# A change to a kernel

A Trainium2 kernel in raw Bass. Each change is traced through the code before it is run; then its result is given, and at the end why.

## The inputs

From the reference program:

~~~python
kernel_name = 'mk_sandwich_d1_jaxref_r8_e04fa8'
_drawn_inputs = setup_inputs
def setup_inputs(seed: int=0):
    np.random.seed(seed)
    _w = jnp.asarray
    def _L0_attn_setup():
        import jax, jax.numpy as jnp
        import numpy as np
        DIM = 256
        HIDDEN = 256
        HEADS = 4
        HD = HIDDEN // HEADS
        EPS = 1e-06
        BATCH = 4
        SEQ = 256
        key = jax.random.key(seed)
        k0, k1, k2, k3 = jax.random.split(key, 4)
        s = 0.02
        x = jax.random.normal(k0, (BATCH, SEQ, DIM), dtype=jnp.float32)
        W_in = jax.random.normal(k1, (HIDDEN, DIM), dtype=jnp.float32) * s
        W_gate = jax.random.normal(k2, (4 * HIDDEN, HIDDEN), dtype=jnp.float32) * s
        b_gate = jnp.zeros((4 * HIDDEN,), dtype=jnp.float32)
        rms_w = jnp.ones((HD,), dtype=jnp.float32)
        W_out = jax.random.normal(k3, (DIM, HIDDEN), dtype=jnp.float32) * s
        return {'x': x, 'W_in': W_in, 'W_gate': W_gate, 'b_gate': b_gate, 'rms_w': rms_w, 'W_out': W_out}
    _L0_attn_in = _L0_attn_setup()
    def _L0_ffn_setup():
        import jax, jax.numpy as jnp
        import numpy as np
        ALPHA = 1.702
        LIMIT = 7.0
        TOP_K = 4
        B, S, H = (1, 128, 256)
        E, D = (16, 256)
        key = jax.random.key(seed)
        ks = jax.random.split(key, 7)
        s = 0.02
        return {'hidden_states': jax.random.normal(ks[0], (B, S, H), dtype=jnp.float32), 'router_weight': jax.random.normal(ks[1], (E, H), dtype=jnp.float32) * s, 'router_bias': jax.random.normal(ks[2], (E,), dtype=jnp.float32) * s, 'gate_up_proj': jax.random.normal(ks[3], (E, H, 2 * D), dtype=jnp.float32) * s, 'gate_up_proj_bias': jax.random.normal(ks[4], (E, 2 * D), dtype=jnp.float32) * s, 'down_proj': jax.random.normal(ks[5], (E, D, H), dtype=jnp.float32) * s, 'down_proj_bias': jax.random.normal(ks[6], (E, H), dtype=jnp.float32) * s}
    _L0_ffn_in = _L0_ffn_setup()
    _d = {'L0_attn_x': _L0_attn_in['x'], 'L0_attn_W_in': _L0_attn_in['W_in'], 'L0_attn_W_gate': _L0_attn_in['W_gate'], 'L0_attn_b_gate': _L0_attn_in['b_gate'], 'L0_attn_rms_w': _L0_attn_in['rms_w'], 'L0_attn_W_out': _L0_attn_in['W_out'], 'L0_ffn_router_weight': _L0_ffn_in['router_weight'], 'L0_ffn_router_bias': _L0_ffn_in['router_bias'], 'L0_ffn_gate_up_proj': _L0_ffn_in['gate_up_proj'], 'L0_ffn_gate_up_proj_bias': _L0_ffn_in['gate_up_proj_bias'], 'L0_ffn_down_proj': _L0_ffn_in['down_proj'], 'L0_ffn_down_proj_bias': _L0_ffn_in['down_proj_bias']}
    _x0 = _d['L0_attn_x']
    _d['L0_attn_x'] = jax.random.normal(jax.random.fold_in(jax.random.key(seed), 1), (16, 256, 256), dtype=_x0.dtype)
    del _x0
    return _d
def setup_inputs(seed=0):
    import zlib
    import numpy as np
    out = dict(_drawn_inputs(seed))
    spreads = {'L0_attn_b_gate': (0.0, 0.1), 'L0_attn_rms_w': (1.0, 0.2)}
    factors = {}
    for name, (base, spread) in spreads.items():
        noise = np.random.default_rng([zlib.crc32(name.encode()), seed]).standard_normal(out[name].shape)
        drawn = base * np.exp(spread * noise) if base else spread * noise
        out[name] = jnp.asarray(drawn.astype(out[name].dtype))
    for name, factor in factors.items():
        out[name] = (out[name] * factor).astype(out[name].dtype)
    return out
~~~

## The kernel

This version passes the check below. Parts that the changes do not touch are left out, as marked.

~~~python
import concourse.bass as bass
from concourse import mybir
from contextlib import ExitStack
import math
import numpy as np
P = 128
BATCH, SEQ, DIM = 16, 256, 256
TOKENS = BATCH * SEQ
HEADS, HD = 4, 64
PAIRS = 2
KT = DIM // P
BLK = 512
BT = BLK // P
NBLK = TOKENS // BLK
NTILE = TOKENS // P
GATES = 4 * DIM
CHUNKS = GATES // P
E, TOPK, FF = 16, 4, 256
ROW = DIM + 2 * E
REGION = TOKENS + P
PAD0 = E * REGION
ZROWS = TOKENS * TOPK
TILES = (ZROWS + E * (P - 1)) // P
UN = 8
YU = 12
ARENA = 15136
MU = 16
NB = 3
NX = 3
A_LAG, D_LAG = 3, 4
HELD = 12
EARLY = 64
AHEAD = 8
PADS_AT = 40
EARLY_AT = 4
COUNT_AT = 27
HEAD = 24
SOLO_ACT, SOLO_Y = 12, 18
LATE = TILES - EARLY
SPARE = TILES - ZROWS // P
LIMIT, ALPHA = 7.0, 1.702
GLU_TOP = LIMIT * (1.0 + math.tanh(LIMIT * ALPHA / 2))
EXP_LOW = 40
LN_EPS, RMS_EPS = 1e-5, 1e-6
MAGIC = float(0x5F1FFFF9)
ROOT_A, ROOT_B = 0.375 * 0.703952253, 0.375 * 0.703952253 * 2.38924456
SUMS = 2
LANES = 3
BATCHES = ((0, 1, 2, 3), (4, 5, 6), (7,))
PART = 1024
PARTS_GU, PARTS_DN = E * KT * 2 * FF // PART, E * KT * DIM // PART
PARTS = PARTS_GU + PARTS_DN
GU0 = PARTS_DN + 1
SLOTS = PARTS + 2
XRING = 5
CONV_DN = ((1, 6), (1, 7), (2, 2), (2, 5), (2, 6), (3, 2), (3, 5), (3, 6))
CONV_GU = ((4, 2), (4, 5), (4, 6), (5, 2), (5, 5), (5, 6), (6, 2), (6, 5), (6, 6), (7, 2), (7, 5), (7, 6),
           (8, 0), (8, 1), (8, 2), (8, 3))
SQUARE_AT = ((0, 6), (0, 7), (0, 7), (1, 0), (1, 1), (1, 2), (1, 3), (1, 3), (1, 5), (1, 5), (1, 5), (1, 6), (1, 7), (1, 7),
             (2, 0), (2, 2), (2, 5), (2, 5), (2, 6), (2, 7), (3, 0), (3, 5), (3, 5), (3, 6))
X_BITS, A_BITS = 11, 9
C_IDENT, C_HALF, C_IOTA, C_BASE, C_DEST, C_SEL = 0, 128, 130, 146, 162, 178
C_PAD = C_SEL + 8 * P
C_SPARE = C_PAD + 2 * E
C_LEN = C_SPARE + 2 * SPARE
DUMP0 = TOKENS
B_TRI, B_ONE = 0, 128
B_LEN = 256
# ... lines 69 to 88 left out
    def __init__(self, eng, sem):
        self.eng, self.sem, self.n = eng, sem, 0
    def __call__(self, ins, apart=False):
        ins.then_inc(self.sem, 1)
        self.n += 1
        self.eng.wait_ge(self.sem, self.n)
        if apart:
            self.eng.nop(nofuse=True)
    def send(self, ins):
        ins.then_inc(self.sem, 1)
        self.n += 1
        return self.n
    def wait(self, count):
        self.eng.wait_ge(self.sem, count)
def build(nc, x, w_in, w_gate, b_gate, rms_w, w_out, w_router, b_router, w_gu, b_gu, w_dn, b_dn,
# ... lines 104 to 106 left out
    ALU = mybir.AluOpType
    ACT = mybir.ActivationFunctionType
    AX = mybir.AxisListType.X
    ds = bass.ds
    ctx = ExitStack()
    with ctx:
        def sb(name, shape, dt=f32):
            return ctx.enter_context(nc.sbuf_tensor(name, shape, dt))
        def sem(name):
            return ctx.enter_context(nc.semaphore(name))
        routed = nc.dram_tensor("routed", [PAD0 + SPARE * P, ROW], f32, kind="Internal").ap()
        neg_mem = nc.dram_tensor("neg_mem", [E, 2 * FF], f32, kind="Internal").ap()
        bias_mem = nc.dram_tensor("bias_mem", [E, 2 * FF], f32, kind="Internal").ap()
        routed16 = routed.bitcast(f16)
        pairs = routed.rearrange("r (c two) -> (r c) two", two=2)
        sums = [nc.dram_tensor(f"sums{a}", [TOKENS + (E + SPARE) * P, DIM], f32, kind="Internal").ap() for a in range(SUMS)]
        X = sb("X", [P, XRING * BT, DIM])
        W = sb("W", [P, SLOTS * PART])
        K = sb("K", [P, C_LEN])
        KB = sb("KB", [P, B_LEN], bf16)
# ... lines 127 to 136 left out
        PS = ctx.enter_context(nc.psum_tensor("PS", [P, 8, 512], f32))
# ... lines 138 to 143 left out
        def cut(n, parts=P):
            lo = at[0]
            at[0] += n
            assert at[0] <= ARENA
            return arena[0:parts, lo:lo + n]
# ... lines 149 to 187 left out
        def tiny(n, dt=f32, parts=P):
            lo = sat[0]
            sat[0] += n
            assert sat[0] <= 1024
            v = small[0:parts, lo:lo + n]
            return v if dt == f32 else v.bitcast(dt)
        bG = tiny(CHUNKS)
        rmsw = tiny(1)
        r_sub = tiny(E)
# ... lines 197 to 232 left out
        before = sb("before", [P, E], bf16)
# ... lines 234 to 247 left out
        xn_ready, xT_mm, xT_ready = sem("xn_ready"), sem("xT_mm"), sem("xT_ready")
        gate_mm, gate_act, f_ready = sem("gate_mm"), sem("gate_act"), sem("f_ready")
        u_ready = sem("u_ready")
        cell_ready, csq_ready, ms_mm = sem("cell_ready"), sem("csq_ready"), sem("ms_mm")
        rms_ready, rT_mm, rT_ready, rb_mm = sem("rms_ready"), sem("rT_mm"), sem("rT_ready"), sem("rb_mm")
        cn_ready, tanh_ready, h_ready = sem("cn_ready"), sem("tanh_ready"), sem("h_ready")
        y_mm, r2_ready, yn_ready = sem("y_mm"), sem("r2_ready"), sem("yn_ready")
        r1_ready, r3_ready = sem("r1_ready"), sem("r3_ready")
        x2_ready, x2T_mm, x2T_ready = sem("x2_ready"), sem("x2T_mm"), sem("x2T_ready")
        log_mm, wdiff, wexp_ready = sem("log_mm"), sem("wdiff"), sem("wexp_ready")
        chosen_ready, rank_mm, before_ready = sem("chosen_ready"), sem("rank_mm"), sem("before_ready")
        slot_ready = sem("slot_ready")
        rows_sent = [sem(f"rows_sent{b}") for b in range(LANES)]
        v_link = sem("v_link")
        cnt_mm, cols_ready = sem("cnt_mm"), sem("cols_ready")
        tab_mm, tab_ready, pad_sent = sem("tab_mm"), sem("tab_ready"), sem("pad_sent")
        x_in = [sem(f"x_in{u}") for u in range(UN)]
        x_mm, xq_ready, ident16_ready = sem("x_mm"), sem("xq_ready"), sem("ident16_ready")
        meta_in = [sem(f"meta_in{u}") for u in range(MU)]
        gu_mm = sem("gu_mm")
        sg_ready, act_ready = sem("sg_ready"), sem("act_ready")
        aT_mm, ah_ready, al_ready, y2_mm = sem("aT_mm"), sem("ah_ready"), sem("al_ready"), sem("y2_mm")
        y2_ready = sem("y2_ready")
        y_sent = [sem(f"y_sent{u}") for u in range(YU)]
        z2_in = [sem(f"z2_in{n}") for n in range(NBLK)]
        zero_ready, zero_sent, x1_sent = sem("zero_ready"), sem("zero_sent"), sem("x1_sent")
        sT_mm, sT_ready = sem("sT_mm"), sem("sT_ready")
        bias_mm, t_ready, rz_ready, yz_ready = sem("bias_mm"), sem("t_ready"), sem("rz_ready"), sem("yz_ready")
        out_sent = sem("out_sent")
        shift_ready, last_ready, last_sent = sem("shift_ready"), sem("last_ready"), sem("last_sent")
        block = ctx.enter_context(nc.Block())
        x_v = x.rearrange("(n p) d -> p n d", p=P)
        out_v = out.rearrange("(n p) d -> p n d", p=P)
        def steps(step):
            for s in range(NBLK + 1):
                step(s)
        def block_x(b):
            return X[:, BT * (b % XRING):BT * (b % XRING + 1), :]
        def order(n):
            return PARTS_GU + n if n < PARTS_DN else n - PARTS_DN
        def place(c):
            return c - PARTS_GU if c >= PARTS_GU else GU0 + c
        def held(table, top, eng, first, n):
            _, values = nc.values_load_multi_w_load_instructions(
                table[0:1, ds(first, n)], engines=[eng], min_val=0, max_val=top,
                skip_runtime_bounds_check_because="the table holds counts, capped at the last spare tile")
            return values
        def part(j):
            return (0, j, EARLY - j) if j < EARLY else (1, j - EARLY, TILES - j)
        def acc_bank(j):
            return j % 3 if j < HEAD else j % 2 if j < EARLY else (j - EARLY + 2) % 3
        def x2T_bank(t, k):
            return k if t < NBLK - 1 else 5 + 2 * k
        def rows_landed(eng, blocks):
            for lane in range(LANES):
                eng.wait_ge(rows_sent[lane], 16 * len(range(lane, BT * TOPK * blocks, LANES)))
        def act_bank(t):
            return 4 if t < SOLO_ACT else 4 + t % 2
        def y_bank(t):
            return 6 if t < SOLO_Y else 6 + t % 2
        def tiles(step, eng=None, name=None):
            known = []
            for j in range(TILES + D_LAG):
                if name and j + 2 >= len(known) and len(known) < TILES:
                    h, at, left = part(len(known))
                    if at == 0:
                        eng.wait_ge(tab_ready, h + 1)
                    known += held(tab_e[h], E - 1, name, at, min(HELD, left))
                if name:
                    step(j, known[j] if j < TILES else None, known[j - D_LAG] if j >= D_LAG else None)
                else:
                    step(j)
        def source(c):
            return W[:, (place(c) + 1) * PART:(place(c) + 2) * PART]
        def halves(c):
            both = W16[:, place(c) * 2 * PART:(place(c) + 1) * 2 * PART].rearrange(
                "p (e h x) -> p h e x", e=2 if c >= PARTS_GU else 1, h=2)
            return both[:, 0, :, :], both[:, 1, :, :]
        def on(s0, lag):
            return 0 <= s0 - lag < NBLK
        @block.sync
        def _(sp):
            sp.sem_inc(squared, 1)
            sp.sem_inc(y2_ready, 2)
            def load_x(b):
                sp.dma_start(block_x(b), x_v[:, BT * b:BT * (b + 1), :]).then_inc(blk_in[b], 16)
            sp.dma_start(WiT, w_in).then_inc(s_gate, 16)
            sp.dma_start(WgT, w_gate).then_inc(s_gate, 16)
            load_x(0)
            sp.dma_start(K[:, :], cst).then_inc(s_const, 16)
            load_x(1)
            sp.dma_start(KBf, cstb).then_inc(s_const, 16)
            sp.dma_start(WoT, w_out).then_inc(s_w, 16)
            sp.dma_start(WrT[:, 0, :], w_router[:, 0, :]).then_inc(s_w, 16)
            sp.dma_start(WrT[0:P - 1, 1, :], w_router[0:P - 1, 1, :]).then_inc(s_w, 16)
            sp.dma_start(WrT[P - 1:P, 1, :], b_router[P - 1:P, :]).then_inc(s_w, 16)
            sp.dma_start(bG, b_gate).then_inc(s_w, 16)
            sp.dma_start(rmsw, rms_w).then_inc(s_w, 16)
            sp.dma_start(brow, b_gu).then_inc(s_w, 16)
            sp.dma_start(nrow, last_rows.rearrange("o e x -> (o e) x")).then_inc(nrow_in, 16)
            sp.dma_start(r_sub, w_router[P - 1:P, KT - 1, :].to_broadcast([P, E])).then_inc(s_w, 16)
            for b in range(2, XRING):
                load_x(b)
            for c in range(0, PARTS_DN, 2):
                sp.dma_start(W[:, (c + 1) * PART:(c + 3) * PART], w_dn[:, c * PART:(c + 2) * PART]).then_inc(s_down, 16)
            for c in range(0, PARTS_GU, 2):
                sp.dma_start(W[:, (GU0 + 1 + c) * PART:(GU0 + 3 + c) * PART],
                             w_gu[:, c * PART:(c + 2) * PART]).then_inc(s_moe[c // 2], 16)
            sp.dma_start(Bdn[:, :], b_dn).then_inc(s_bdn, 16)
            sp.wait_ge(brow_ready, 1)
            sp.dma_start(bias_mem, brow).then_inc(bias_out, 16)
            sp.wait_ge(nrow_ready, 1)
            sp.dma_start(neg_mem, nrow).then_inc(nrow_out, 16)
            def store_x1(t):
                sp.wait_ge(r3_ready, t + 1)
                sp.dma_start(out_v[:, BT * t:BT * (t + 1), :], block_x(t)).then_inc(x1_sent, 16)
            def ring_x(b):
                store_x1(b - XRING)
                sp.wait_ge(x1_sent, 16 * (b - XRING + 1))
                sp.wait_ge(x2_ready, b - XRING + 1)
                load_x(b)
            ring_x(XRING)
            sp.wait_ge(zero_ready, 1)
            for a in range(SUMS):
                sp.dma_start(sums[a][0:TOKENS, :].rearrange("(n p) d -> p n d", p=P),
                             zero[:, :].unsqueeze(1).to_broadcast([P, NTILE, DIM])).then_inc(zero_sent, 16)
            ring_x(XRING + 1)
            sp.wait_ge(minus_done, 16 * E)
            sp.wait_ge(bias_out, 16)
            sp.dma_start(W[P - 1:P, (GU0 + 1) * PART:(GU0 + 1 + PARTS_GU) * PART]
                         .rearrange("o (e k x) -> o e k x", e=E, k=KT)[:, :, KT - 1, :],
                         bias_mem.rearrange("(o e) x -> o e x", o=1)).then_inc(bias_in, 16)
            for b in range(XRING + 2, NBLK):
                ring_x(b)
            spare = routed[PAD0:PAD0 + SPARE * P, :].rearrange("(k p) d -> p k d", p=P)
            sp.dma_start(spare[:, :, 0:ROW - 2], K[:, C_PAD - DIM:C_SPARE - 2].unsqueeze(1).to_broadcast([P, SPARE, ROW - 2])).then_inc(pad_sent, 16)
            sp.dma_start(spare[:, :, ROW - 2:ROW], K[:, C_SPARE:C_LEN].rearrange("p (k d) -> p k d", d=2)).then_inc(pad_sent, 16)
            for t in range(NBLK - XRING, NBLK - 1):
                store_x1(t)
            def pad(e):
                if e == 0:
                    sp.wait_ge(tab_ready, 2)
                first = held(tab_pad, E * REGION - P, mybir.EngineType.SP, e, 1)
                sp.dma_start(routed[ds(first[0], P), :], K[:, C_PAD - DIM:C_SPARE]).then_inc(pad_sent, 16)
            sp.wait_ge(gate_mm, NBLK * CHUNKS)
            rows_at, pairs_at = [], []
            for j in range(TILES):
                h, at, left = part(j)
                if at == 0:
                    sp.wait_ge(tab_ready, h + 1)
                    if h:
                        sp.wait_ge(pad_sent, 16 * (E + 2))
                    rows_landed(sp, NBLK if h else EARLY_AT + 1)
                if len(rows_at) == j:
                    top = PAD0 + (SPARE - 1) * P
                    rows_at += held(tab_row[h], top, mybir.EngineType.SP, at, min(HELD, left))
                    pairs_at += held(tab_m[h], top * (ROW // 2) + DIM // 2 + E - 1, mybir.EngineType.SP, at, min(HELD, left))
                u = j % UN
                if j >= UN:
                    sp.wait_ge(x_mm, j + 1 - UN)
                sp.dma_start(xrow[u], routed16[ds(rows_at[j], P), 0:2 * DIM]).then_inc(x_in[u], 16)
                if j >= MU:
                    sp.wait_ge(y_sent[(j - MU) % YU], 16 * ((j - MU) // YU + 1))
                sp.dma_start(meta[j % MU], pairs[ds(pairs_at[j], P, ROW // 2), :]).then_inc(meta_in[j % MU], 16)
                if 0 <= j - PADS_AT < E:
                    pad(j - PADS_AT)
            for u in range(YU):
                sp.wait_ge(y_sent[u], 16 * len(range(u, TILES, YU)))
            for g in range(NBLK):
                sp.dma_start(z[g], sums[0][BLK * g:BLK * (g + 1), :].rearrange("(u p) d -> p u d", p=P)).then_inc(blk_in[g], 16)
                sp.dma_start(z2[g], sums[1][BLK * g:BLK * (g + 1), :].rearrange("(u p) d -> p u d", p=P)).then_inc(z2_in[g], 16)
            g = NBLK - 1
            for h in range(2):
                sp.wait_ge(last_ready, h + 1)
                sp.dma_start(out_v[:, BT * g + 2 * h:BT * g + 2 * h + 2, :],
                             z[g][:, 2 * h:2 * h + 2, :]).then_inc(last_sent, 16)
            sp.wait_ge(out_sent, 16 * (NBLK - 1))
            sp.wait_ge(last_sent, 32)
        @block.tensor
        def _(pe):
            mm = nc.tensor.matmul
            pe.wait_ge(s_gate, 16 * 2)
            for n in range(2):
                for m in range(KT):
                    for k in range(KT):
                        last = mm(PS[:, 2 * n + m, :], WiT[:, k, m * P:(m + 1) * P],
                                  WgT[:, k, n * 512:(n + 1) * 512], start=(k == 0), stop=(k == KT - 1))
                    last.then_inc(wc_mm, 1)
            def keep_busy(count, bank):
                for _ in range(count):
                    mm(PS[:, bank, 0:B_LEN], triB, KB[:, :], start=True, stop=True)
            def transposes_x(t):
                pe.wait_ge(xn_ready, t + 1)
                for k in range(KT):
                    for j in range(BT):
                        last = nc.tensor.transpose(PS[:, k, j * P:(j + 1) * P], xn[:, j, k * P:(k + 1) * P], ident)
                    last.then_inc(xT_mm, 1)
            def gates(t, c):
                if t or c >= 2:
                    pe.wait_ge(gate_act, 8 * t + (c - 1))
                for k in range(KT):
                    if c == 0:
                        pe.wait_ge(xT_ready, 2 * t + (k + 1))
                    last = mm(PS[:, 2 + c % 2, :], WcT[:, k, c * P:(c + 1) * P], xT[:, k, :],
                              start=(k == 0), stop=(k == KT - 1))
                last.then_inc(gate_mm, 1)
            def mean_square(t):
                if t < 1:
                    keep_busy(8, 6)
                pe.wait_ge(csq_ready, t + 1)
                for j in range(BT):
                    for q in range(PAIRS):
                        last = mm(PS[:, 6, HEADS * j + 2 * q:HEADS * j + 2 * q + 2], csq[:, q, j * P:(j + 1) * P],
                                  K[:, C_HALF:C_HALF + 2], start=True, stop=True)
                last.then_inc(ms_mm, 1)
            def rms_transpose(t):
                pe.wait_ge(rms_ready, t + 1)
                nc.tensor.transpose(PS[0:BT * HEADS, 6, P:2 * P], rs[:, BT:BT + BT * HEADS], ident).then_inc(rT_mm, 1)
            def rms_spread(t):
                if t:
                    pe.wait_ge(yn_ready, t)
                if t < 1:
                    keep_busy(6, 4)
                pe.wait_ge(rT_ready, t + 1)
                for q in range(PAIRS):
                    for j in range(BT):
                        lo = C_SEL + (j * PAIRS + q) * P
                        last = mm(PS[:, 4 + q, j * P:(j + 1) * P], K[0:BT * HEADS, lo:lo + P], rT,
                                  start=True, stop=True)
                last.then_inc(rb_mm, 1)
            def out_product(t):
                pe.wait_ge(h_ready, t + 1)
                for j in range(BT):
                    for q in range(PAIRS):
                        last = mm(PS[:, 4 + j // 2, (j % 2) * DIM:(j % 2 + 1) * DIM], hT[:, q, j * P:(j + 1) * P],
                                  WoT[:, q, :], start=(q == 0), stop=(q == PAIRS - 1))
                last.then_inc(y_mm, 1)
            def transposes_x2(t):
                pe.wait_ge(x2_ready, t + 1)
                for k in range(KT):
                    if t == NBLK - 1 and k:
                        pe.wait_ge(slot_ready, t)
                    for j in range(BT):
                        last = nc.tensor.transpose(PS[:, x2T_bank(t, k), j * P:(j + 1) * P], x2[:, j, k * P:(k + 1) * P], ident)
                    last.then_inc(x2T_mm, 1)
            def logits(t):
                if t:
                    pe.wait_ge(slot_ready, t)
                if t == 0:
                    pe.wait_ge(wr_ready, 2)
                    pe.wait_ge(scale_ready, 1)
                pe.wait_ge(x2T_ready, 2 * t + 2)
                for j in range(BT):
                    for k in range(KT):
                        last = mm(logit[:, j, :], x2T[:, k, j * P:(j + 1) * P], WrT[:, k, :],
                                  start=(k == 0), stop=(k == KT - 1))
                last.then_inc(log_mm, 1)
            def ranks(t):
                pe.wait_ge(chosen_ready, t + 1)
                pe.wait_ge(before_ready, t + 1)
                R = PS[:, 7, 256:256 + BT * E].rearrange("p (j e) -> p j e", e=E)
                if t == EARLY_AT:
                    mm(PS[:, 7, 448:448 + E], oneB, before[:, :], start=True, stop=False)
                    mm(PS[:, 7, 448:448 + E], oneB, chosen[:, 0, :], start=False, stop=False)
                    for j in range(1, BT):
                        mm(PS[:, 7, 448:448 + E], oneB, chosen[:, j, :], start=False, stop=(j == BT - 1))
                mm(R, triB, chosen[:, :, :], start=True, stop=False)
                mm(R, oneB, before[:, :].unsqueeze(1).to_broadcast([P, BT, E]), start=False, stop=False)
                for j in range(BT - 1):
                    last = mm(R[:, j + 1:BT, :], oneB,
                              chosen[:, j:j + 1, :].to_broadcast([P, BT - 1 - j, E]),
                              start=False, stop=(j == BT - 2))
                last.then_inc(rank_mm, 1)
            def peaks(n):
                pe.wait_ge(peak_ready, n + 1)
                nc.tensor.transpose(PS[:, 7, 320:320 + P], spread, ident).then_inc(peak_mm, 1)
            def table_rows(h):
                pe.wait_ge(cols_ready, h + 1)
                n = LATE if h else EARLY
                for i in range(2):
                    last = mm(PS[0:1, 2, P + i * P:P + i * P + n], cols[:, i:i + 1], K[:, C_IDENT:C_IDENT + n],
                              start=True, stop=True)
                last.then_inc(tab_mm, 1)
            def step(s):
                new, mid, old = on(s, 0), on(s, 1), on(s, 2)
                for c in range(CHUNKS):
                    if (s, c) == (NBLK, 3):
                        table_rows(0)
                    if c == CHUNKS - 1 and on(s, -1):
                        transposes_x(s + 1)
                    if s == 1 and new and c == 0:
                        keep_busy(6, 6)
                    if new:
                        gates(s, c)
                    if c == 2 and mid:
                        mean_square(s - 1)
                    if (s, c) in ((1, 6), (4, 0)):
                        peaks(s // 4)
                    if c == 3 and mid:
                        rms_transpose(s - 1)
                    if c == 4 and mid:
                        rms_spread(s - 1)
                    if c == 4 and old:
                        transposes_x2(s - 2)
                    if s < NBLK:
                        if c == 5 and old:
                            logits(s - 2)
                        if c == 5 and mid:
                            out_product(s - 1)
                        if c == CHUNKS - 1 and old:
                            ranks(s - 2)
                            keep_busy(4, 6)
                if s == NBLK:
                    logits(NBLK - 2)
                    out_product(NBLK - 1)
            pe.wait_ge(s_const, 32)
            pe.wait_ge(s_w, 16 * 8)
            pe.wait_ge(wc_copy, 2)
            transposes_x(0)
            pe.wait_ge(kb_ready, 1)
            pe.wait_ge(wc_copy, 4)
            steps(step)
            pe.wait_ge(low_done, PARTS)
            def row_transposes(j):
                pe.wait_ge(x_in[j % UN], 16 * (j // UN + 1))
                if j >= 1:
                    pe.wait_ge(xq_ready, j)
                for k in range(2 * KT):
                    last = nc.tensor.transpose(xT16[:, k * P:(k + 1) * P], xrow[j % UN][:, k * P:(k + 1) * P], ident16[:, :])
                last.then_inc(x_mm, 1)
            def gate_up(j, e):
                acc = PS[:, acc_bank(j), :]
                pe.wait_ge(xq_ready, j + 1)
                if HEAD + 2 <= j < EARLY:
                    pe.wait_ge(act_ready, j - 1)
                w = W16[:, ds(e * (2 * PART) + GU0 * 2 * PART, 2 * PART)]
                for k in range(KT):
                    hi, lo = [w[:, h * PART + k * 2 * FF:h * PART + (k + 1) * 2 * FF] for h in range(2)]
                    mm(acc, xq[j % NX][:, k, :], hi, start=(k == 0), stop=False)
                    mm(acc, xq[j % NX][:, k, :], lo, start=False, stop=False)
                    last = mm(acc, xq[j % NX][:, KT + k, :], hi, start=False, stop=(k == KT - 1))
                last.then_inc(gu_mm, 1)
            def act_transposes(j):
                pe.wait_ge(act_ready, j + 1)
                if j == 0:
                    pe.wait_ge(yn_ready, NBLK)
                elif j <= SOLO_ACT:
                    pe.wait_ge(al_ready, j)
                elif j == SOLO_ACT + 1:
                    pe.wait_ge(x2T_ready, KT * NBLK)
                for k in range(KT):
                    last = nc.tensor.transpose(PS[:, act_bank(j), k * P:(k + 1) * P],
                                               act_[j % NB][:, k * P:(k + 1) * P], ident)
                last.then_inc(aT_mm, 1)
            def down(j, e):
                pe.wait_ge(y2_ready, j + (2 if j <= SOLO_Y else 1))
                if j == SOLO_Y + 1:
                    pe.wait_ge(slot_ready, NBLK)
                pe.wait_ge(ah_ready, j + 1)
                pe.wait_ge(al_ready, j + 1)
                acc = PS[:, y_bank(j), 0:DIM]
                w = W16[:, ds(e * PART, PART)]
                for k in range(KT):
                    hi, lo = [w[:, h * PART // 2 + k * DIM:h * PART // 2 + (k + 1) * DIM] for h in range(2)]
                    mm(acc, ah[j % 2][:, k, :], hi, start=(k == 0), stop=False)
                    mm(acc, ah[j % 2][:, k, :], lo, start=False, stop=False)
                    last = mm(acc, al[j % 2][:, k, :], hi, start=False, stop=(k == KT - 1))
                last.then_inc(y2_mm, 1)
            def tile_step(j, new, old):
                if j + 1 < TILES:
                    row_transposes(j + 1)
                if 0 <= j - A_LAG < TILES:
                    act_transposes(j - A_LAG)
                if j >= D_LAG:
                    down(j - D_LAG, old)
                if j < TILES:
                    gate_up(j, new)
                if j == 0:
                    ranks(NBLK - 2)
                if j == 11:
                    transposes_x2(NBLK - 1)
                if j == 13:
                    logits(NBLK - 1)
                if j == 16:
                    ranks(NBLK - 1)
                if j == COUNT_AT:
                    pe.wait_ge(before_ready, NBLK + 1)
                    mm(PS[:, 2, 0:E], oneB, before[:, :], start=True, stop=True).then_inc(cnt_mm, 1)
                if j == COUNT_AT + 3:
                    table_rows(1)
            pe.wait_ge(ident16_ready, 1)
            pe.wait_ge(gate_act, CHUNKS * NBLK)
            row_transposes(0)
            tiles(tile_step, pe, mybir.EngineType.PE)
            def transpose_weights(g):
                if g >= 2:
                    pe.wait_ge(sT_ready, g - 1)
                for u in range(BT):
                    last = nc.tensor.transpose(PS[0:E, 6 + g % 2, u * P:(u + 1) * P], Wd[:, BT * g + u, :], ident)
                last.then_inc(sT_mm, 1)
            def biases(g):
                pe.wait_ge(sT_ready, g + 1)
                if g >= 3:
                    pe.wait_ge(t_ready, g - 2)
                for u in range(BT):
                    last = mm(PS[:, 2 * (g % 3) + u // 2, (u % 2) * DIM:(u % 2 + 1) * DIM],
                              sT[g][:, u * P:(u + 1) * P], Bdn[:, :], start=True, stop=True)
                last.then_inc(bias_mm, 1)
            pe.wait_ge(y2_ready, TILES + 2)
            pe.wait_ge(s_bdn, 16)
            for g in range(NBLK):
                transpose_weights(g)
            for g in range(NBLK):
                biases(g)
        @block.scalar
        def _(act):
            def copy(o, i, **kw):
                return nc.scalar.activation(o, i, ACT.Copy, **kw)
            def evac_wc(n, m):
                act.wait_ge(wc_mm, 2 * n + m + 1)
                copy(WcT[:, m, n * 512:(n + 1) * 512], PS[:, 2 * n + m, :]).then_inc(wc_copy, 1)
            def evac_x(t):
                for k in range(KT):
                    act.wait_ge(xT_mm, 2 * t + (k + 1))
                    copy(xT[:, k, :], PS[:, k, :]).then_inc(xT_ready, 1)
            def gate_chunk(t, c):
                kind, q = c // 2, c % 2
                if c == 0 and t >= 1:
                    act.wait_ge(u_ready, t)
                if c == 2 and t >= 1:
                    act.wait_ge(cell_ready, t)
                if c == 6 and t >= 2:
                    act.wait_ge(h_ready, t - 1)
                act.wait_ge(gate_mm, 8 * t + (c + 1))
                nc.scalar.activation((g_c, g_i, g_f, g_o[t % 2])[kind][:, q, :], PS[:, 2 + c % 2, :],
                                     ACT.Exp if kind == 1 else ACT.Tanh, bias=bG[:, c:c + 1],
                                     scale=1.0 if kind < 2 else 0.5).then_inc(gate_act, 1)
                if c == 5:
                    act.wait_ge(gate_act, 8 * t + 6)
                    copy(g_f, g_f, bias=0.5, scale=0.5).then_inc(f_ready, 1)
            def norm_x(t, lo, hi):
                for j in range(lo, hi):
                    n = slice(BT * t + j, BT * t + j + 1)
                    last = nc.scalar.activation(xn[:, j, :], block_x(t)[:, j, :], ACT.Identity,
                                                bias=mr1[:, n], scale=r1[:, n])
                if hi == BT:
                    last.then_inc(xn_ready, 1)
            def norm_x1(t):
                act.wait_ge(r3_ready, t + 1)
                if t:
                    act.wait_ge(lo_ready, t)
                for j in range(BT):
                    last = nc.scalar.activation(x2[:, j, 0:DIM - 1], block_x(t)[:, j, 0:DIM - 1],
                                                ACT.Identity, bias=mr3[:, j:j + 1], scale=rs[:, j:j + 1])
                last.then_inc(x2_ready, 1)
            def row_high(t):
                if t < 2:
                    act.wait_ge((bias_out, nrow_out)[t], 16)
                act.wait_ge(x2_ready, t + 1)
                if t >= 2:
                    rows_landed(act, t - 1)
                copy(rows16[t % 2][:, :, 0:DIM], x2, scale=float(2 ** X_BITS)).then_inc(hi_ready, 1)
            def square(t):
                act.wait_ge(cell_ready, t + 1)
                if t:
                    act.wait_ge(y_mm, t)
                nc.scalar.activation(csq, cell, ACT.Square).then_inc(csq_ready, 1)
            def rms_row(t):
                act.wait_ge(rT_mm, t + 1)
                copy(rT, PS[0:BT * HEADS, 6, P:2 * P]).then_inc(rT_ready, 1)
            def tanh_c(t):
                act.wait_ge(cn_ready, t + 1)
                nc.scalar.activation(cn, cn, ACT.Tanh, scale=rmsw).then_inc(tanh_ready, 1)
            def norm_y(t):
                act.wait_ge(r2_ready, t + 1)
                if t:
                    act.wait_ge(log_mm, t)
                for j in range(BT):
                    last = nc.scalar.activation(yn[:, j, :], PS[:, 4 + j // 2, (j % 2) * DIM:(j % 2 + 1) * DIM],
                                                ACT.Identity, bias=mr2[:, j:j + 1], scale=r2[:, j:j + 1])
                last.then_inc(yn_ready, 1)
            def evac_x2(t):
                for k in range(KT):
                    act.wait_ge(x2T_mm, 2 * t + (k + 1))
                    copy(x2T[:, k, :], PS[:, x2T_bank(t, k), :]).then_inc(x2T_ready, 1)
            def weights_exp(t):
                act.wait_ge(wdiff, t + 1)
                nc.scalar.activation(wexp, wexp, ACT.Exp).then_inc(wexp_ready, 1)
            def squares(n):
                c = order(n)
                if c == PARTS_GU:
                    act.wait_ge(s_down, 16 * PARTS_DN // 2)
                if c < PARTS_GU and c % 2 == 0:
                    act.wait_ge(s_moe[c // 2], 16)
                act.wait_ge(squared, n + 1)
                nc.scalar.activation(junk, source(c), ACT.Square, accum_out=ssq[:, c:c + 1]).then_inc(squared, 1)
            def high(n):
                c = order(n)
                if n == 0:
                    act.wait_ge(scale_ready, 1)
                if n == PARTS_DN:
                    act.wait_ge(scale_ready, 2)
                    act.wait_ge(bias_in, 16)
                if n:
                    act.wait_ge(low_done, n)
                hi, lo = halves(c)
                nc.scalar.activation(hi, source(c).rearrange("p (e x) -> p e x", e=2 if c >= PARTS_GU else 1), ACT.Copy,
                                     scale=w_scale[c >= PARTS_GU]).then_inc(high_done, 1)
            def weight_work(s, c):
                for n, at in enumerate(SQUARE_AT):
                    if at == (s, c):
                        squares(n)
                for n, at in enumerate(CONV_DN + CONV_GU):
                    if at == (s, c):
                        high(n)
            def step(s):
                mid, old = on(s, 1), on(s, 2)
                for c in range(CHUNKS):
                    if c == 5 and old:
                        evac_x2(s - 2)
                    if c == 5 and mid:
                        tanh_c(s - 1)
                    if c == CHUNKS - 1 and on(s, -1):
                        act.wait_ge(gate_mm, 8 * s + 8)
                        evac_x(s + 1)
# ... lines 773 to 814 left out
            def evac_row(j):
                act.wait_ge(x_mm, j + 1)
                if j >= NX:
                    act.wait_ge(gu_mm, j + 1 - NX)
                copy(xq[j % NX].rearrange("p k t -> p (k t)"), xT16).then_inc(xq_ready, 1)
# ... lines 820 to 851 left out
            def evac_weights(g):
                act.wait_ge(sT_mm, g + 1)
                copy(sT[g], PS[0:E, 6 + g % 2, :]).then_inc(sT_ready, 1)
            def batch_of(g):
                b = [g in groups for groups in BATCHES].index(True)
                return b, BT * (g - BATCHES[b][0])
            def shift_last(g):
                b, m = batch_of(g)
                act.wait_ge(rz_ready, b + 1)
                for u in range(BT):
                    nc.scalar.activation(block_x(g)[:, u, :], block_x(g)[:, u, :], ACT.Identity,
                                         bias=mr4[b % 2][:, m + u:m + u + 1]).then_inc(shift_ready, 1)
            def norm_z(g):
                b, m = batch_of(g)
                act.wait_ge(rz_ready, b + 1)
                n = b % 2
                for u in range(BT):
                    last = nc.scalar.activation(z[g][:, u, :], z[g][:, u, :], ACT.Identity,
                                                bias=mr4[n][:, m + u:m + u + 1], scale=r4[n][:, m + u:m + u + 1])
                last.then_inc(yz_ready, 1)
# ... lines 872 to 877 left out
        def _(pool):
            def wait(s, n):
                pool.wait_ge(s, n)
                if not isinstance(n, int):
                    pool.nop(nofuse=True)
            def scatter(t):
                b = t % 2
                pool.wait_ge(slot_ready, t + 1)
                pool.wait_ge(lo_ready, t + 1)
                for jk in range(BT * TOPK if t < NBLK - 2 else AHEAD):
                    n = BT * TOPK * t + jk
                    lane = n % LANES
                    if n >= LANES:
                        pool.wait_ge(rows_sent[lane], 16 * (n // LANES))
                    idx = slot[b][:, jk:jk + 1].bitcast(u32)
                    pool.indirect_dma_start(routed, bass.IndirectOffsetOnAxis(ap=idx, axis=0),
                                            rows[b][:, jk // TOPK, :], None).then_inc(rows_sent[lane], 16)
# ... lines 895 to 904 left out
            def late_row(n):
                t, jk = divmod(BT * TOPK * (NBLK - 2) + AHEAD + n, BT * TOPK)
                if jk == 0:
                    pool.wait_ge(slot_ready, t + 1)
                    pool.wait_ge(lo_ready, t + 1)
                idx = slot[t % 2][:, jk:jk + 1].bitcast(u32)
                pool.indirect_dma_start(routed, bass.IndirectOffsetOnAxis(ap=idx, axis=0),
                                        rows[t % 2][:, jk // TOPK, :], None).then_inc(rows_sent[(BT * TOPK * t + jk) % LANES], 16)
# ... lines 913 to 929 left out
        def _(dve):
            v = nc.vector
            L = Link(dve, v_link)
            def newton(w, o, last=None):
                a, b, y, s = na[:, 0:w], nb_[:, 0:w], ny[:, 0:w], nv[:, 0:w]
                L(v.tensor_scalar(y.bitcast(i32), s.bitcast(i32), -0.5, MAGIC, ALU.mult, ALU.add))
                L(v.tensor_tensor(a, y, y, ALU.mult))
                L(v.scalar_tensor_tensor(b, a, -ROOT_A, s, ALU.mult, ALU.mult))
                L(v.scalar_tensor_tensor(y, b, ROOT_B, y, ALU.add, ALU.mult))
                L(v.tensor_tensor(a, y, y, ALU.mult))
                L(v.scalar_tensor_tensor(b, a, 64.0 / 9, s, ALU.mult, ALU.mult))
                L(v.scalar_tensor_tensor(a, b, -10.0 / 3, b, ALU.add, ALU.mult))
                (last or L)(v.scalar_tensor_tensor(o, a, 5.0, y, ALU.add, ALU.mult))
# ... lines 943 to 945 left out
            def stats_x(b):
                for j in range(BT):
                    last = v.bn_stats(st2[:, j, :], block_x(b)[:, j, :])
                L(last, True)
                for j in range(BT):
                    last = v.bn_aggr(mv1[:, BT * b + j, :], st2[:, j, :])
                L(last)
            def norms_x(lo, hi):
                L(v.tensor_scalar(nv[:, 0:hi - lo], mv1[:, lo:hi, 1], LN_EPS, None, ALU.add))
                newton(hi - lo, r1[:, lo:hi])
                v.scalar_tensor_tensor(mr1[:, lo:hi], mv1[:, lo:hi, 0], -1.0, r1[:, lo:hi], ALU.mult,
                                       ALU.mult).then_inc(r1_ready, 1)
# ... lines 958 to 977 left out
            def scan(t):
                dve.wait_ge(gate_act, 8 * t + 4)
                L(v.tensor_tensor(g_i, g_i, g_c, ALU.mult))
                dve.sem_inc(u_ready, 1)
                dve.wait_ge(f_ready, t + 1)
                for q in range(PAIRS):
                    for b in range(BLK // SEQ):
                        w = slice(b * SEQ, (b + 1) * SEQ)
                        last = v.tensor_tensor_scan(cell[:, q, w], g_f[:, q, w], g_i[:, q, w], 0.0,
                                                    ALU.mult, ALU.add)
                last.then_inc(cell_ready, 1)
            def stats(src, mv, eps):
                dve.nop(nofuse=True)
                for j in range(BT):
                    last = v.bn_stats(st2[:, j, :], src(j))
                L(last, True)
                for j in range(BT):
                    last = v.bn_aggr(mv[:, j, :], st2[:, j, :])
                L(last)
                L(v.tensor_scalar(nv[:, 0:BT], mv[:, :, 1], eps, None, ALU.add))
            def residual(t):
                dve.wait_ge(yn_ready, t + 1)
                L(v.tensor_tensor(block_x(t), block_x(t), yn, ALU.add))
                stats(lambda j: block_x(t)[:, j, :], mv3, LN_EPS)
# ... lines 1002 to 1011 left out
                    def done(ins):
                        ins.then_inc(rms_ready, 1)
                        dve.wait_ge(rms_ready, t + 1)
# ... lines 1015 to 1024 left out
            def y_stats(t):
                dve.wait_ge(y_mm, t + 1)
                stats(lambda j: PS[:, 4 + j // 2, (j % 2) * DIM:(j % 2 + 1) * DIM], mv2, 4 * LN_EPS)
            def y_norm(done=r2_ready):
                a, b, y, x = na[:, 0:BT], nb_[:, 0:BT], ny[:, 0:BT], nv[:, 0:BT]
                L(v.tensor_scalar(y.bitcast(i32), x.bitcast(i32), -0.5, MAGIC, ALU.mult, ALU.add))
                L(v.tensor_tensor(a, y, y, ALU.mult))
                L(v.scalar_tensor_tensor(b, a, -ROOT_A, x, ALU.mult, ALU.mult))
                L(v.scalar_tensor_tensor(y, b, ROOT_B, y, ALU.add, ALU.mult))
                L(v.tensor_tensor(a, y, y, ALU.mult))
                L(v.scalar_tensor_tensor(b, a, 64.0 / 9, x, ALU.mult, ALU.mult))
                L(v.scalar_tensor_tensor(a, b, -10.0 / 3, b, ALU.add, ALU.mult))
                L(v.scalar_tensor_tensor(r2, a, 5.0, y, ALU.add, ALU.mult))
                v.scalar_tensor_tensor(mr2, mv2[:, :, 0], -1.0, r2, ALU.mult, ALU.mult).then_inc(done, 1)
            def scale_cell(t):
                dve.wait_ge(rb_mm, t + 1)
                v.tensor_tensor(cn, cell, PS[:, 4:6, :], ALU.mult).then_inc(cn_ready, 1)
            def hidden(t):
                dve.wait_ge(tanh_ready, t + 1)
                v.scalar_tensor_tensor(hT, g_o[t % 2], 1.0, cn, ALU.add, ALU.mult).then_inc(h_ready, 1)
            JK = [P, BT, TOPK, E]
# ... lines 1046 to 1059 left out
            def row_low(t):
                dve.wait_ge(hi_ready, t + 1)
                v.scalar_tensor_tensor(rows16[t % 2][:, :, DIM:2 * DIM], x2, float(2 ** X_BITS),
                                       rows16[t % 2][:, :, 0:DIM], ALU.mult, ALU.subtract).then_inc(lo_ready, 1)
            def row_tails(t):
                Wb = Wd[:, ds(BT * t, BT), :]
                tails = rows[t % 2][:, :, DIM:ROW].rearrange("p j (e two) -> p j e two", two=2)
                v.tensor_scalar(tails[:, :, :, 0].bitcast(i32), dest.unsqueeze(2).to_broadcast([P, BT, E]),
                                float(BLK * t), None, ALU.add)
                dve.wait_ge(wexp_ready, t + 1)
                dve.wait_ge(chosen_ready, t + 1)
                L(v.tensor_tensor(wexp, wexp, chosen[:, :, :], ALU.mult))
                L(v.tensor_reduce(wsum, wexp, AX, ALU.add))
                L(v.reciprocal(wsum, wsum))
                L(v.tensor_tensor(Wb, wexp, wsum.unsqueeze(2).to_broadcast([P, BT, E]), ALU.mult))
                L(v.tensor_scalar(tails[:, :, :, 1], Wb, 0.5, None, ALU.mult))
            def slots(t):
# ... lines 1077 to 1083 left out
                with nc.allow_low_precision("one term of a sum is not zero, and it is an integer"):
                    v.tensor_reduce(slot[t % 2].rearrange("p (j k) -> p j k", k=TOPK), prod[:, :, :, :], AX,
                                    ALU.add).then_inc(slot_ready, 1)
                L(v.tensor_reduce(mstep[:, :], chosen[:, :, :].rearrange("p j e -> p e j"), AX, ALU.add))
                v.tensor_tensor(before[:, :], before[:, :], mstep[:, :], ALU.add).then_inc(before_ready, 1)
            def peak_row(which):
                lo, hi = ((0, PARTS_GU), (PARTS_GU, PARTS))[which]
                dve.wait_ge(squared, 1 + (PARTS_DN if which else PARTS))
                L(v.tensor_reduce(peak, ssq[:, lo:hi], AX, ALU.max))
                v.tensor_copy(spread, peak.to_broadcast([P, P])).then_inc(peak_ready, 1)
# ... lines 1094 to 1101 left out
                def power(o, sign, exponent):
                    return v.tensor_scalar(o.bitcast(i32), expo, sign * 2.0 ** 23, exponent * 2.0 ** 23, ALU.mult, ALU.add)
# ... lines 1104 to 1118 left out
            def low():
                n = lows[0]
                lows[0] += 1
                dve.wait_ge(high_done, n + 1)
                hi, lo = halves(order(n))
                e = 2 if order(n) >= PARTS_GU else 1
                v.scalar_tensor_tensor(lo, source(order(n)).rearrange("p (e x) -> p e x", e=e), w_scale[e - 1],
                                       hi, ALU.mult, ALU.subtract).then_inc(low_done, 1)
# ... lines 1127 to 1147 left out
            def left_over():
                L(v.memset(taken, 0.0))
                L(v.tensor_scalar(ends, ends, float(EARLY), None, ALU.min))
                L(v.tensor_copy(taken[:, 0:1], ends[:, 0:1]))
                L(v.tensor_tensor(taken[:, 1:E], ends[:, 1:E], ends[:, 0:E - 1], ALU.subtract))
                L(v.tensor_tensor(rise, taken[:, 1:E + 1], taken[:, 0:E], ALU.subtract))
                L(v.tensor_scalar(rise, rise, float(P), float(REGION), ALU.mult, ALU.add))
                L(v.tensor_tensor(from_row, taken[:, 0:1], nth, ALU.add))
                L(v.tensor_scalar(from_row, from_row, float(P), None, ALU.mult))
            def table_ints(h):
                n = LATE if h else EARLY
                row_at, e_at = [PS[0:1, 2, P + i * P:P + i * P + n] for i in range(2)]
                dve.wait_ge(tab_mm, h + 1)
                v.tensor_copy(tab_e[h][:, :], e_at)
                L(v.tensor_scalar(e_base[:, 0:n], e_at, float(DIM // 2), None, ALU.add))
                v.tensor_copy(tab_row[h][:, :], row_at)
                v.scalar_tensor_tensor(tab_m[h][:, :], row_at, float(ROW // 2), e_base[:, 0:n], ALU.mult,
                                       ALU.add).then_inc(tab_ready, 1)
# ... lines 1166 to 1232 left out
            def a_low(j):
                dve.wait_ge(ah_ready, j + 1)
                v.scalar_tensor_tensor(al[j % 2], PS[:, act_bank(j), 0:FF].rearrange("p (k t) -> p k t", k=KT),
                                       act_scale, ah[j % 2], ALU.mult, ALU.subtract).then_inc(al_ready, 1)
# ... lines 1237 to 1270 left out
            def total(g):
                flat, flat2 = [a[g].rearrange("p u d -> p (u d)") for a in (z, z2)]
                bias = PS[:, 2 * (g % 3):2 * (g % 3) + 2, :].rearrange("p b x -> p (b x)")
                dve.wait_ge(blk_in[g], 32)
                dve.wait_ge(bias_mm, g + 1)
                L(v.scalar_tensor_tensor(flat, flat, y_inv, bias, ALU.mult, ALU.add))
                dve.wait_ge(z2_in[g], 16)
                v.scalar_tensor_tensor(flat, flat2, y_inv, flat, ALU.mult, ALU.add).then_inc(t_ready, 1)
# ... lines 1279 to 1296 left out
            def add_last(g):
                b = len(BATCHES) - 1
                m = BT * (g - BATCHES[b][0])
                for u in range(BT):
                    dve.wait_ge(shift_ready, u + 1)
                    last = v.scalar_tensor_tensor(z[g][:, u, :], z[g][:, u, :], r4[b % 2][:, m + u:m + u + 1],
                                                  block_x(g)[:, u, :], ALU.mult, ALU.add)
                    if u % 2:
                        last.then_inc(last_ready, 1)
# ... lines 1306 to 1308 left out
def kernel(**inputs):
# ... lines 1310 to 1312 left out
    def tiles_of(w):
        return np.ascontiguousarray(w.reshape(-1, P, w.shape[-1]).transpose(1, 0, 2))
    order = (3, 0, 1, 2)
    wg = a["L0_attn_W_gate"].reshape(PAIRS, 2, 4, HD, DIM)[:, :, order].transpose(2, 0, 1, 3, 4).reshape(GATES, DIM)
    bg = a["L0_attn_b_gate"].reshape(PAIRS, 2, 4, HD)[:, :, order].transpose(2, 0, 1, 3).reshape(CHUNKS, P)
    gu = a["L0_ffn_gate_up_proj"].reshape(E, KT, P, FF, 2).transpose(2, 0, 1, 4, 3)
    dn = a["L0_ffn_down_proj"].reshape(E, KT, P, DIM).transpose(2, 0, 1, 3)
    cst, cstb = constants()
    arrays = {
# ... lines 1322 to 1325 left out
        "rms_w": np.ascontiguousarray(np.tile(a["L0_attn_rms_w"], 2).reshape(P, 1)),
# ... lines 1327 to 1338 left out
    args = [nc.dram_tensor(n, v.shape, f32, kind="ExternalInput").ap() for n, v in arrays.items()]
    out = nc.dram_tensor("out", [TOKENS, DIM], f32, kind="ExternalOutput").ap()
# ... lines 1341 to 1344 left out
~~~

## The check

Each version is built for the chip and then run in the instruction-level simulator with its race detector on. The run must end, and the outputs must be finite and agree with the reference within bounds. A version can fail by a data race, a semaphore race, a deadlock, NaN or inf, wrong values, a read of memory that it has not written, or a refusal by the build. The simulator fills memory that was never written with NaN and refuses most reads of bytes that still belong to an earlier tile.

## Change 1, to the kernel above

~~~diff
--- before.py
+++ after.py
@@ -454,6 +454,9 @@
             def mean_square(t):
                 if t < 1:
                     keep_busy(8, 6)
+                if t == NBLK - 1:
+                    pe.wait_ge(gate_act, CHUNKS * NBLK - 1)
+                    keep_busy(60, 6)
                 pe.wait_ge(csq_ready, t + 1)
                 for j in range(BT):
                     for q in range(PAIRS):
@@ -461,6 +464,9 @@
                                   K[:, C_HALF:C_HALF + 2], start=True, stop=True)
                 last.then_inc(ms_mm, 1)
             def rms_transpose(t):
+                if t == NBLK - 1:
+                    pe.wait_ge(yn_ready, t)
+                    keep_busy(12, 4)
                 pe.wait_ge(rms_ready, t + 1)
                 nc.tensor.transpose(PS[0:BT * HEADS, 6, P:2 * P], rs[:, BT:BT + BT * HEADS], ident).then_inc(rT_mm, 1)
             def rms_spread(t):
@@ -468,6 +474,8 @@
                     pe.wait_ge(yn_ready, t)
                 if t < 1:
                     keep_busy(6, 4)
+                if t == NBLK - 1:
+                    keep_busy(4, 4)
                 pe.wait_ge(rT_ready, t + 1)
                 for q in range(PAIRS):
                     for j in range(BT):
@@ -558,6 +566,8 @@
                             ranks(s - 2)
                             keep_busy(4, 6)
                 if s == NBLK:
+                    pe.wait_ge(slot_ready, NBLK - 2)
+                    keep_busy(22, 7)
                     logits(NBLK - 2)
                     out_product(NBLK - 1)
             pe.wait_ge(s_const, 32)
~~~

### Trace

1. The hunks, in order.
   - `mean_square`: for t = 7, adds `pe.wait_ge(gate_act, CHUNKS * NBLK - 1)` (63) and 60 matmuls into PS bank 6, columns 0:256.
   - `rms_transpose`: for t = 7, adds a wait for yn_ready 7 and 12 matmuls into bank 4, columns 0:256.
   - `rms_spread`: for t = 7, adds 4 matmuls into bank 4 after the existing yn_ready wait.
   - `step` at s = 8: adds a wait for slot_ready 6 and 22 matmuls into bank 7, columns 0:256, before `logits(6)`.
   - No semaphore is incremented anywhere new.

2. Operands. `keep_busy` runs `mm(PS[:, bank, 0:B_LEN], triB, KB[:, :], start=True, stop=True)`: bf16 in SBUF to 256 fp32 in one bank, legal for TensorE. KB is loaded before use: `pe.wait_ge(kb_ready, 1)` stands ahead of `steps(step)`. `ranks(7)` still uses triB and oneB from KB later, so the operand is live at s = 8.

3. Can gate_act reach 63? At s = 8, `new` is false and c = 0, 1 issue nothing, so every `gates(7, c)` is already queued. Gate chunk (7,6) on ScalarE waits for gate_mm 63 and `act.wait_ge(h_ready, t - 1)`, which is 6, the hidden of block 5. Before it in step 7 comes `tanh_c(6)`, needing rb_mm 7, which PE issued at s = 7, c = 4. Nothing needs PE work of s = 8. The old code had `gates(7,7)` wait for 62, one less. The count is one per chunk, since the g_f copy increments f_ready instead. The wait is met.

4. Is bank 6 free at s = 8, c = 2? Its occupants from block 6 are `PS[:, 6, 0:16]` (mean squares) and `PS[0:16, 6, 128:256]` (the transpose). The mean squares are read by VectorE before rms_ready 7, which `rms_transpose(6)` waited for. The transpose is read by `rms_row`, which increments rT_ready; `rms_spread(6)` waited for 7 at s = 7, c = 4. All later bank 6 writes are PE's own, and matmuls start and complete in program order per the TensorE page of the Trainium skill. The real `mean_square(7)` matmuls follow and each starts afresh, so the filler values in 0:16 vanish before ms_mm 8.

5. Bank 4 in `rms_transpose(7)`. Its content is y of block 6 from `out_product(6)`. Readers are `y_stats(6)` and `norm_y(6)`. norm_y waits for r2_ready 7, which follows y_stats, and reads bank 4 before yn_ready 7. The new wait is exactly that count, so both reads are over. The earlier scale_cell(6) read precedes cn_ready 7, tanh and h_ready 7, which `out_product(6)` waited for. After the filler, `rms_spread(7)` overwrites all 512 columns with start=True, and only then comes rb_mm 8. The 4 fillers in `rms_spread` sit behind the same wait.

6. Could the earlier yn_ready wait lock up? It moves from c = 4 to c = 3, ahead of rT_mm 8. A cycle needs `rms_row(7)` before `norm_y(6)` on ScalarE, or VectorE work that needs rT_mm 8 before `y_norm(6)`. On VectorE the first printed step depending on it is `scale_cell(7)`, via rb_mm 8, which already sat behind yn_ready 7. On ScalarE the order lies in the omitted lines. Printed evidence: `out_product(6)` is issued at s = 7, c = 5, and norm_y's other wait, log_mm 6, is met by `logits(5)` at the same c. `transposes_x2(6)` at s = 8, c = 4 needs x2_ready 7, which needs r3_ready 7, residual(6) and yn_ready 7. So norm_y(6) belongs at the end of step 7 or the start of step 8, while rms_row(7) lies after PE's c = 3. No printed line shows a cycle; a small uncertainty remains.

7. Does `table_rows(0)` at (8,3) interfere? It precedes rms_transpose and writes bank 2, untouched by the diff.

8. Bank 7: does 0:256 destroy anything live? Printed uses up to this point are R at 256:320, peaks at 320:448 and the early count at 448:464. `logits(6)` waits for slot_ready 6 as well, so the wait is not new. Slot_ready 6 follows VectorE's use of block 5's ranks. The peaks are consumed before scale_ready 2, needed in step 4. The count feeds cols_ready 1, already waited for by `table_rows(0)`. Start=True clears accumulate bits, but the groups of `ranks(5)` are closed and the next R group starts itself. The placement of `logit` is omitted; every other PE target is printed, and whichever bank holds it, `logits(6)` rewrites it after the filler, while block 5's logits were consumed before chosen_ready 6.

9. Weighing: the fillers write banks whose readers are all behind waits that PE has met, and real data overwrites them. The riskiest access is the 12-matmul filler on bank 4, closed by `pe.wait_ge(yn_ready, t)`. The remaining risk is ScalarE's unseen order of norm_y(6) and rms_row(7). The forecast is a pass.

Verdict before the run: it passes the check (chance of passing: 88 in 100).

### Result

The version passed the check.

## Why change 1 passed

A near version failed with a data race:

~~~text
PsumBankConflict: PSUM bank conflict (core 0): DVE READ(PS) and the earlier PE WRITE(PS) both use PSUM bank 7, partitions 0-31, and nothing orders them: the earlier instruction is PE instruction #634 and engine DVE is only synchronized with PE instructions through #620.
Prior Instruction I-3380 :  PE Matmult out=[dt.float32@PS_set+3584:[[4096, 128], [1, 256]]] in=[dt.bfloat16@KB_set:[[256, 128], [1, 256]], dt.bfloat16@KB_set:[[256, 128], [1, 128]]] start_tensor_calc=True stop_tensor_calc=True tile_size=(128, 128) tile_position=(0, 0) 
[cut]
~~~

From that version to this one:

~~~diff
--- before.py
+++ after.py
@@ -466,5 +466,6 @@
             def rms_transpose(t):
                 if t == NBLK - 1:
-                    keep_busy(12, 7)
+                    pe.wait_ge(yn_ready, t)
+                    keep_busy(12, 4)
                 pe.wait_ge(rms_ready, t + 1)
                 nc.tensor.transpose(PS[0:BT * HEADS, 6, P:2 * P], rs[:, BT:BT + BT * HEADS], ident).then_inc(rT_mm, 1)
~~~

The place where this could most easily break is the filler in `rms_transpose(7)`. It writes a bank that other engines may still be reading.

The near version wrote `keep_busy(12, 7)` there with no wait in front. At s = 8, c = 3, PE has queued `ranks(5)`, but no printed wait shows that VectorE has finished reading that result from bank 7. PE waits for slot_ready 6 only later, before `logits(6)`. The message names the pair: a DVE read of PS and a PE matmul at PS+3584, which is bank 7, column 0 (7 × 512). The DVE read is likely block 5's ranks, R at columns 256:320; the lines of `slots` that would show it are left out.

If so, the columns differ (0:256 against 256:320). The message blames bank 7, partitions 0-31, and the Trainium skill's PSUM page also states the rule by bank and quadrant, not by address.

In this version the same fillers go to bank 4 behind `pe.wait_ge(yn_ready, t)` with t = 7. That count comes from `norm_y(6)`, the last reader of y in bank 4, and `norm_y` itself waits for r2_ready 7, which follows `y_stats(6)`. The remaining bank 7 filler, `keep_busy(22, 7)`, stands behind `pe.wait_ge(slot_ready, NBLK - 2)`, which is 6.

On a chip. No chip run of this version is shown, and a pass in the simulator leaves that open.

The trace in hindsight. The forecast was right, and step 5 decided it: yn_ready 7 ends the bank 4 reads before the 12 fillers. Step 8 gave the matching reason for bank 7, slot_ready 6.

One statement in step 8 is false: "every other PE target is printed". `row_transposes` writes `xT16`, whose placement is also left out. The conclusion does not depend on it, since those transposes come after `steps(step)`.

Step 6 rested on ScalarE's left-out order when it placed `norm_y(6)` before `rms_row(7)`. The pass settles that the earlier yn_ready wait causes no deadlock in the simulated run. Step 8 also took the end of the rank reads from partly left-out `slots`; the pass fits it.

To carry over. When filler matmuls are added to a PSUM bank, find the last access by each other engine to anything in that bank and quadrant, whatever its columns, and check that PE has waited for a count that follows it before the filler.
